# A change to a kernel

A Trainium2 kernel in raw Bass. Each change is traced through the code before it is run; then its result is given, and at the end why.

## The inputs

The reference program's inputs, by name, type and shape:

~~~text
L0_attn_x: float32 [4, 512, 1024]
L0_attn_w_qkv: float32 [1536, 1024]
L0_attn_b_qkv: float32 [1536]
L0_attn_w_o: float32 [1024, 1024]
L0_attn_b_o: float32 [1024]
L0_ffn_gate_w: float32 [8, 1024]
L0_ffn_base_w: float32 [1024, 1024]
L0_ffn_base_b: float32 [1024]
L0_ffn_lora_A: float32 [8, 16, 1024]
L0_ffn_lora_B: float32 [8, 1024, 16]
~~~

## The kernel

This version passes the check below. Parts that the changes do not touch are left out, as marked.

~~~python
from contextlib import ExitStack
import concourse.bass as bass
from concourse import mybir
F32 = mybir.dt.float32
F32R = mybir.dt.float32r
ALU = mybir.AluOpType
ACT = mybir.ActivationFunctionType
AX_X = mybir.AxisListType.X
P = 128
D = 1024
KC = D // P
BATCH, SEQ = 4, 512
NT = BATCH * SEQ // P
TT = SEQ // P
HEADS, KV, HD = 32, 8, 32
REP = HEADS // KV
NG = BATCH * KV
EXP, RANK = 8, 16
ER = EXP * RANK
AGW = EXP + ER
FW = AGW + D
EPS = 1e-5
SCALING = 2.0
INV_SQRT_HD = float(HD) ** -0.5
HALF = 512
MASKED = -1.0e30
OUT_SPLIT = (KC + 1) * D
FFN_COLS = [(0, AGW + 256), (AGW + 256, 384), (AGW + 640, 384)]
PAIRS = 5
QCOLS = 2 * PAIRS * P
VD = KV * HD
QKV = QCOLS + VD
USES = PAIRS + 2
EVACS = 4 * PAIRS + TT
KROWS = 3 * HD
XRING = 3
SLOTS = 4
PIECE = 384
NPIECE = OUT_SPLIT // PIECE
WO_LOADS = 8
WO_LOAD = OUT_SPLIT // WO_LOADS
ROWS = [(0, (0, 1, 2, 3)), (1, (0, 1)), (1, (2, 3))] + [(qb, (h,)) for qb in (2, 3) for h in range(REP)]
NR = len(ROWS)
SCORES = [(kc, qb) for kc in range(TT) for qb in range(kc, TT)]
NS = len(SCORES)
# ... lines 46 to 51 left out
def ring_units():
    step = [("R", 0), ("R", 1), ("R", 2), ("T", 0)] + [("R", i) for i in range(3, NR)]
    units = [("R", 0, i, i % 2) for i in range(NR)]
    for n in range(-1, NG):
        for at, (kind, i) in enumerate(step):
            group = n + 2 if kind == "R" else n + 1
            if group < NG:
                units.append((kind, group, i, (NR + at) % 2 if n < 0 else at % 3))
# ... lines 60 to 64 left out
    at = [u[:3] for u in RING].index(unit)
# ... lines 66 to 72 left out
def wait(eng, sem, value):
    if value > 0:
        eng.wait_ge(sem, value)
# ... lines 76 to 79 left out
    return t if p < TT and t < NT else None
def final_cols(t):
    return [slice(0, HALF), slice(HALF, D)] if t == NT - 1 else [slice(0, D)]
def build(nc, x, w_qkv, b_qk, b_v, w_out, b_o, w_ffn, b_ffn, cos_t, sin_t, ident_h, causal_h, before_h, out):
    q_scratch = nc.dram_tensor("q_scratch", [BATCH, PAIRS - 1, 2, 2, P, SEQ], F32).ap()
# ... lines 85 to 90 stand in the diff
        start = arena_at + 128
        limit = arena_at + arena_bytes
        def sem(name):
            return ctx.enter_context(nc.semaphore(name))
        class Map:
            def __init__(self, at, size=None):
                self.at = at
                self.end = limit if size is None else at + size
            def __call__(self, name, shape, dtype=F32):
                size = mybir.dt.size(dtype)
                for n in shape[1:]:
                    size *= n
                t = nc.alloc_sbuf_tensor_at(name, shape, dtype, offset=self.at)
                self.at += -(-size // 32) * 32
                assert self.at <= self.end, (name, self.at - self.end)
                return t
        m = Map(start)
# ... lines 108 to 110 left out
        ones = m("ones", [P, HD])
        ln_st = [m(f"ln_st{j}", [P, 2, 6]) for j in range(LN)]
        ln_mv = [m(f"ln_mv{j}", [P, 2]) for j in range(LN)]
        ln_rs = [m(f"ln_rs{j}", [P, 1]) for j in range(LN)]
        ln_nm = [m(f"ln_nm{j}", [P, 1]) for j in range(LN)]
# ... lines 116 to 122 stand in the diff
        shift_h = [m(f"shift_h{j}", [REP * TT, P], F32R) for j in range(2)]
        shift_l = [m(f"shift_l{j}", [REP * TT, P], F32R) for j in range(2)]
        b_at = m.at
        b_size = 2 * KC * QKV * 4
        c_at = b_at + b_size
        cd_size = 2 * KC * SEQ * 4
        d_at = c_at + cd_size
        e_at = d_at + cd_size
        e_size = XRING * D * 4
        f_at = e_at + e_size
        m = Map(b_at, b_size)
# ... lines 134 to 136 left out
        wq_raw = Map(wq_l_at)("wq_raw", [P, KC, QKV])
        xt_h, xt_l = [], []
        for j, at in enumerate((c_at, d_at)):
            m = Map(at, cd_size)
            xt_h.append(m(f"xt_h{j}", [P, KC, SEQ], F32R))
            xt_l.append(m(f"xt_l{j}", [P, KC, SEQ], F32R))
        m = Map(d_at, cd_size)
        x_first = [m(f"x_first{j}", [P, D]) for j in range(TT)]
        causal = m("causal", [P, P])
        m = Map(e_at, e_size)
        x_ring = [m(f"x_ring{j}", [P, D]) for j in range(XRING)]
        m = Map(f_at)
        cos_sb = m("cos_sb", [P, SEQ])
        sin_sb = m("sin_sb", [P, SEQ])
        turn = [m(f"turn{j}", [P, 2, 2, SEQ]) for j in range(2)]
        turn_h = [m(f"turn_h{j}", [P, 2, SEQ], F32R) for j in range(2)]
# ... lines 153 to 156 left out
        m = Map(b_at, b_size)
        wo_h = m("wo_h", [P, OUT_SPLIT], F32R)
        wo_l_at = m.at
        wo_l = m("wo_l", [P, OUT_SPLIT], F32R)
        wo_raw = Map(wo_l_at)("wo_raw", [P, OUT_SPLIT])
        bo_row = m("bo_row", [P, D])
        bf_row = m("bf_row", [P, D])
        sums_at = m.at
        key_sum = [m(f"key_sum{j}", [P, 2, REP, P]) for j in range(2)]
# ... lines 166 to 168 left out
        m = Map(c_at, cd_size)
        for s in range(SLOTS):
            if s == SLOTS - 1:
                m = Map(e_at + SPILL, e_size - SPILL)
            q_t.append(m(f"q_t{s}", [P, REP, SEQ], F32R))
            k_t.append(m(f"k_t{s}", [P, SEQ], F32R))
        m = Map(d_at, cd_size + SPILL)
        prob = [m("prob0", [P, NS, REP, P])]
# ... lines 177 to 193 stand in the diff
        x1_last = Map(m.at)("x1_2", [P, D])
        after_x1 = m.at + D * 4
        wf_at |= {4: after_x1, 2: after_x1 + 2 * FW * 4, 3: e_at + SPILL, 6: f_rest, 7: f_at, 5: f_at + 2 * FW * 4}
        wf_h = [Map(wf_at[c])(f"wf_h{c}", [P, FW], F32R) for c in range(KC)]
        wf_l = [Map(wf_at[c] + FW * 4)(f"wf_l{c}", [P, FW], F32R) for c in range(KC)]
        wf_raw = [Map(wf_at[c] + FW * 4)(f"wf_raw{c}", [P, FW]) for c in range(KC)]
        m = Map(x1_at, 2 * D * 4)
        x1 = [m(f"x1_{j}", [P, D]) for j in range(2)] + [x1_last]
        m = Map(sums_at, 2 * D * 4)
# ... lines 203 to 211 stand in the diff
        equal = m("equal", [P, EXP, EXP])
        low = m("low", [P, EXP, RANK])
        low_h = m("low_h", [P, P], F32R)
        low_l = m("low_l", [P, P], F32R)
        logit = m("logit", [P, EXP])
# ... lines 217 to 222 left out
        bank = [ctx.enter_context(nc.psum_tensor(f"bank{i}", [P, HALF], F32)) for i in range(8)]
# ... lines 224 to 256 left out
        shift_hi = sem("shift_hi")
        shift_sb = sem("shift_sb")
        shift_loaded = [sem(f"shift_loaded{s}") for s in range(SLOTS)]
        score_ps = sem("score_ps")
        prob_ready = sem("prob_ready")
# ... lines 262 to 275 stand in the diff
        o_ps = sem("o_ps")
        y_step = sem("y_step")
        y_scale = sem("y_scale")
        y_norm = sem("y_norm")
        xt2_ps = sem("xt2_ps")
# ... lines 281 to 296 left out
        PROJECTED = 2 * USES * BATCH
        ALL_PAIRS = PAIRS * BATCH
# ... lines 299 to 303 left out
        def pairs_stored(eng, last):
            for j in range(2):
                eng.wait_ge(qk_stored[j], 32 * ((last - j) // 2 + 1))
# ... lines 307 to 309 left out
        def xt_bank(t, h):
            return bank[2 * t + h] if t < TT else bank[h]
        def row_bank(n, i):
            return bank[RING_BANK["R", n, i]]
        def shift_bank(n):
            return bank[RING_BANK["T", n, 0]]
        @block.sync
        def _(sp):
# ... lines 318 to 321 left out
            def load_x(t):
                r = (t - TT) % XRING
                wait(sp, xt_ps, t - XRING + 1 if t >= TT + XRING else 0)
# ... lines 325 to 334 left out
            sp.dma_start(bias_v[:], b_v[0].partition_broadcast(P)).then_inc(row_loaded, 16)
# ... lines 336 to 339 left out
            def store_pair(b, p):
                k = PAIRS * b + p
                j = k % 2
                dst = q_scratch[b, p] if p < PAIRS - 1 else k_scratch[b]
                sp.wait_ge(rope_hi, 2 * k + 2)
                sp.dma_start(dst[0].rearrange("r p t -> p r t"), turn_h[j][:].bitcast(F32)).then_inc(qk_stored[j], 16)
                sp.wait_ge(rope_lo, 2 * k + 2)
                sp.dma_start(dst[1].rearrange("r p t -> p r t"), turn[j][:, :, 1, :]).then_inc(qk_stored[j], 16)
# ... lines 348 to 350 left out
            def load_group(n):
                b, g = n // KV, n % KV
                s = n % SLOTS
                if n < SLOTS - 1:
                    sp.wait_ge(proj_ps, 2 * USES * (BATCH - 1))
                elif n == SLOTS - 1:
                    sp.wait_ge(xt_ps, NT)
                else:
                    sp.wait_ge(score_ps, NS * (n - SLOTS + 1))
                pairs_stored(sp, PAIRS * b + PAIRS - 1)
                cols = slice(REP * SEQ * (g % 2), REP * SEQ * (g % 2) + REP * SEQ)
                q = q_scratch[b, g // 2].rearrange("l r (d h) t -> (l r d) (h t)", d=HD // 2)
                k = k_scratch[b].rearrange("l r (d h) t -> (l r d) (h t)", d=HD // 2)[:, SEQ * g:SEQ * g + SEQ]
                q_dst = q_t[s][:].rearrange("p h t -> p (h t)").bitcast(F32)
                k_dst = k_t[s][:].bitcast(F32)
                sp.dma_start(q_dst[0:2 * HD, :], q[:, cols]).then_inc(qk_loaded[s], 16)
                sp.dma_start(q_dst[2 * HD:KROWS, :], q[0:HD, cols]).then_inc(qk_loaded[s], 16)
                sp.dma_start(k_dst[0:HD, :], k[0:HD, :]).then_inc(qk_loaded[s], 16)
                sp.dma_start(k_dst[HD:KROWS, :], k[:, :]).then_inc(qk_loaded[s], 16)
            def load_v(b):
                if b < 2:
                    sp.wait_ge(proj_ps, PROJECTED)
                else:
                    sp.wait_ge(pv_ps, KV * (b - 1))
                for j in range(2):
                    sp.wait_ge(v_stored[j], 16 * TT // 2 * (b + 1))
                src = v_scratch.rearrange("(b t) p c -> b p t c", t=TT)[b]
                sp.dma_start(v_sb[b % 2][:], src).then_inc(v_loaded[b % 2], 16)
            def load_shift(n):
                s = n % SLOTS
                sp.wait_ge(shift_sb, n + 1)
                for i, part in enumerate((shift_h, shift_l)):
                    dst = q_t[s][KROWS + i:KROWS + i + 1, :, :].bitcast(F32)
                    sp.dma_start(dst, part[n % 2][:].bitcast(F32)).then_inc(shift_loaded[s], 16)
            def load_out(i):
                cols = slice(WO_LOAD * i, WO_LOAD * (i + 1))
                sp.wait_ge(proj_ps, PROJECTED)
                sp.dma_start(wo_raw[:, cols], w_out[:, cols]).then_inc(wo_loaded[i], 16)
# ... lines 389 to 394 stand in the diff
                        for n in range(SLOTS):
                            load_group(n)
                    store_pair(b, p)
                    t = tile_after(b, p)
                    if t is not None and t + XRING < NT:
                        load_x(t + XRING)
                    if b == BATCH - 1 and p == 3:
# ... lines 402 to 406 left out
            load_v(0)
            load_out(0)
            def load_ffn(c):
                sp.dma_start(wf_raw[c][:], w_ffn[:, c, :]).then_inc(wf_loaded[c], 16)
# ... lines 411 to 428 stand in the diff
                        sp.wait_ge(att_stored[j], 16 * (NG // 2))
                elif t >= X1:
                    sp.wait_ge(z_step, 9 * (t - X1) + 9)
                sp.dma_start(x1[t % X1][:], x[t]).then_inc(res_loaded[t % X1], 16)
# ... lines 433 to 440 stand in the diff
                    load_out(n)
                if n == WO_LOADS:
                    sp.dma_start(bo_row[:], b_o[0].partition_broadcast(P)).then_inc(late_loaded, 16)
                    sp.dma_start(bf_row[:], b_ffn[0].partition_broadcast(P)).then_inc(late_loaded, 16)
                if n == WO_LOADS + 2:
                    pairs_stored(sp, ALL_PAIRS - 1)
                    for j in range(2):
                        sp.wait_ge(v_stored[j], 16 * NT // 2)
                    load_ffn(6)
                if n + SLOTS < NG:
# ... lines 451 to 457 stand in the diff
                if n == NG - 2:
                    sp.wait_ge(score_ps, NS * (NG - 1))
                    load_ffn(1)
            sp.wait_ge(pv_ps, NG - 1)
            sp.wait_ge(den_ps, NG - 1)
            load_ffn(4)
            load_ffn(2)
            sp.wait_ge(score_ps, NS * NG)
            load_ffn(3)
            sp.dma_start(before[:], before_h[0].partition_broadcast(P)).then_inc(late_loaded, 16)
            sp.wait_ge(pv_ps, NG)
# ... lines 469 to 478 stand in the diff
                    sp.dma_start(out[t][:, cols], z[:, cols]).then_inc(out_stored, 16)
# ... lines 480 to 485 stand in the diff
                        load_res(t + 2)
            sp.wait_ge(out_stored, 16 * (NT + 1))
        @block.gpsimd
        def _(pool):
            def scale_and_shift(j, count, before_it):
                nc.gpsimd.tensor_tensor(ln_rs[j][:], ln_ve[j][:], minus_half[:], ALU.pow).then_inc(count, 1)
                pool.wait_ge(count, before_it + 1)
                nc.gpsimd.tensor_tensor(ln_nm[j][:], ln_mm[j][:], ln_rs[j][:], ALU.mult).then_inc(count, 1)
# ... lines 494 to 496 left out
            def rope_pair(b, p):
# ... lines 498 to 501 left out
                nc.gpsimd.tensor_tensor(r[:, 0, 0, :], r[:, 0, 0, :], r[:, 0, 1, :], ALU.subtract
# ... lines 503 to 505 left out
                for i in range(2):
                    pool.wait_ge(rope_hi, 2 * k + i + 1)
                    nc.gpsimd.tensor_tensor(r[:, i, 1, :], r[:, i, 0, :], h[:, i, :].bitcast(F32), ALU.subtract
# ... lines 509 to 513 left out
            for b in range(BATCH):
# ... lines 515 to 521 left out
            def mask(n, kc):
                i = FIRST[kc]
                pool.wait_ge(prob_ready, NS * n + i + 1)
                block_of = prob[n % 2][:, i, :, :]
                nc.gpsimd.affine_select(out=block_of, in_=block_of, compare_op=ALU.is_ge, fill=0.0, base=0,
                                        pattern=[[0, REP], [1, P]], channel_multiplier=-1).then_inc(prob_masked, 1)
            def add_keys(n, i, total, a, b):
                pool.wait_ge(prob_ready, NS * n + b + 1)
                if i < 2:
                    wait(pool, den_ps, n - 1)
# ... lines 532 to 535 left out
            def piece_lo(i):
                cols = slice(PIECE * i, PIECE * (i + 1))
                pool.wait_ge(wo_hi, i + 1)
                nc.gpsimd.tensor_tensor(wo_l[:, cols], wo_raw[:, cols], wo_h[:, cols].bitcast(F32), ALU.subtract
# ... lines 540 to 551 left out
            def scale_y(t):
                pool.wait_ge(y_step, 13 * t + 7)
                wait(pool, y_norm, 2 * t)
# ... lines 555 to 567 left out
        def _(act):
# ... lines 569 to 573 left out
            def transposed1(t):
                b, tt = t // TT, t % TT
                wait(act, proj_ps, 2 * USES * (b - 1))
                act.wait_ge(xt_ps, t + 1)
                for h in range(2):
                    last = nc.scalar.copy(xt_h[b % 2][:, 4 * h:4 * h + 4, P * tt:P * tt + P],
                                          xt_bank(t, h)[:].rearrange("p (c t) -> p c t", t=P))
                last.then_inc(xt_hi, 1)
            def wq_to_hi(c):
                act.wait_ge(wq_loaded[c], 16)
                nc.scalar.copy(wq_h[:, c, :], wq_raw[:, c, :]).then_inc(wq_hi, 1)
            def rope_to_hi(b, p):
# ... lines 586 to 588 left out
                for i in range(2):
                    act.wait_ge(rope_sum, 2 * k + i + 1)
                    nc.scalar.copy(turn_h[k % 2][:, i, :], turn[k % 2][:, i, 0, :]).then_inc(rope_hi, 1)
# ... lines 592 to 608 left out
            def shift_to_hi(n):
# ... lines 610 to 612 left out
                nc.scalar.copy(shift_h[n % 2][:], shift_bank(n)[0:REP * TT, 0:P]).then_inc(shift_hi, 1)
            for b in range(BATCH):
                for p in range(PAIRS):
# ... lines 616 to 619 left out
                    if b == BATCH - 1 and p == 2:
# ... lines 621 to 623 left out
            def piece_hi(i):
                cols = slice(PIECE * i, PIECE * (i + 1))
                act.wait_ge(wo_loaded[(PIECE * (i + 1) - 1) // WO_LOAD], 16)
                nc.scalar.copy(wo_h[:, cols], wo_raw[:, cols]).then_inc(wo_hi, 1)
            def exps(n, i):
                if i == 0:
                    wait(act, pv_ps, n - 1)
                    wait(act, den_ps, n - 1)
                    if n == 1:
                        pairs_stored(act, ALL_PAIRS - 1)
                        for j in range(2):
                            act.wait_ge(v_stored[j], 16 * NT // 2)
                act.wait_ge(score_ps, NS * n + i + 1)
                nc.scalar.activation(prob[n % 2][:, i, :, :].rearrange("p h q -> p (h q)"),
# ... lines 638 to 655 stand in the diff
                exps(n, 1)
# ... lines 657 to 662 stand in the diff
                if n == NG - 5:
                    split_ffn(0)
            def normalise_y(t):
                act.wait_ge(y_scale, 4 * t + 2)
                nc.scalar.activation(y[:], y[:], ACT.Identity, bias=ln_nm[0][:], scale=ln_rs[0][:]
                                     ).then_inc(y_norm, 1)
# ... lines 669 to 672 left out
            def transposed2(t):
                act.wait_ge(xt2_ps, t + 1)
                for h in range(2):
                    nc.scalar.copy(xt2_h[:, 4 * h:4 * h + 4, :].rearrange("p c t -> p (c t)"), bank[2 + h][:]
# ... lines 677 to 680 left out
            def low_to_sbuf(t):
                act.wait_ge(low_ps, t + 1)
                nc.scalar.copy(low_h[:], bank[7][:, 0:P]).then_inc(low_hi, 1)
            def normalise_z(t):
                act.wait_ge(z_scale, 2 * t + 2)
                for cols in final_cols(t):
                    nc.scalar.activation(z[:, cols], z[:, cols], ACT.Identity, bias=ln_nm[1][:],
# ... lines 688 to 693 stand in the diff
            normalise_x1(0)
            split_ffn(5)
            split_ffn(6)
            transposed2(0)
            split_ffn(7)
            for t in range(NT + 1):
                if t == NT - 1:
                    low_to_sbuf(t - 1)
                if 1 <= t < NT:
                    transposed2(t)
                if t > 0:
# ... lines 705 to 714 stand in the diff
        @block.vector
        def _(dve):
            def statistics(src, j, count, before_it):
                for h in range(2):
                    nc.vector.bn_stats(ln_st[j][:, h, :], src[:, HALF * h:HALF * h + HALF]).then_inc(count, 1)
# ... lines 720 to 723 left out
                nc.vector.tensor_scalar(ln_mm[j][:], ln_mv[j][:, 0:1], -1.0, None, ALU.mult).then_inc(count, 1)
            def stats1(t):
                x_wait(dve, t)
                wait(dve, xn_ready, t - LN + 1)
                statistics(x_in(t), t % LN, ln1_step, 5 * t)
            def lo1(t):
                b, tt = t // TT, t % TT
                dve.wait_ge(xt_hi, t + 1)
                for h in range(2):
                    part = (slice(None), slice(4 * h, 4 * h + 4), slice(P * tt, P * tt + P))
                    last = nc.vector.tensor_tensor(
                        xt_l[b % 2][part], xt_bank(t, h)[:].rearrange("p (c t) -> p c t", t=P),
                        xt_h[b % 2][part].bitcast(F32), ALU.subtract)
                last.then_inc(xt_ready, 1)
            def wq_to_lo(c):
                dve.wait_ge(wq_hi, c + 1)
                nc.vector.tensor_tensor(wq_l[:, c, :], wq_raw[:, c, :], wq_h[:, c, :].bitcast(F32), ALU.subtract
                                        ).then_inc(wq_ready, 1)
            def rope_half(b, p, i):
# ... lines 743 to 746 left out
                half = bank[2 + 2 * (u % 3) + i]
                bias = bias_qk[:, 2 * p + i:2 * p + i + 1]
                dve.wait_ge(proj_ps, 2 * u + i + 1)
                for j, factor in enumerate((cos_sb, sin_sb) if i == 0 else (sin_sb, cos_sb)):
                    nc.vector.scalar_tensor_tensor(out=r[:, j, i, :], in0=half[:], scalar=bias, in1=factor[:],
                                                   op0=ALU.add, op1=ALU.mult).then_inc(evac, 1)
            def v_bias(t):
# ... lines 754 to 756 left out
                wait(dve, v_stored[t % 2], 16 * (t // 2))
                nc.vector.tensor_tensor(v_out[t % 2][:], bank[2 + 2 * (u % 3) + tt % 2][:, 0:VD], bias_v[:], ALU.add
                                        ).then_inc(evac, 1)
            def maxima(n, i):
# ... lines 761 to 763 left out
                if i == 0:
                    wait(dve, shift_ps, n - 1)
# ... lines 766 to 768 left out
            def shift_lo(n):
                dve.wait_ge(shift_hi, n + 1)
                nc.vector.tensor_tensor(shift_l[n % 2][:], shift_bank(n)[0:REP * TT, 0:P],
                                        shift_h[n % 2][:].bitcast(F32), ALU.subtract).then_inc(shift_sb, 1)
# ... lines 773 to 793 left out
            for b in range(BATCH - 1):
# ... lines 795 to 804 left out
            b = BATCH - 1
            dve.wait_ge(xt_ps, NT)
            dve.wait_ge(proj_ps, 2 * USES * (BATCH - 1))
            for slot in range(SLOTS):
                nc.vector.memset(k_t[slot][KROWS:P, :].bitcast(F32), 1.0).then_inc(k_ones, 1)
            for p in range(PAIRS):
                for i in range(2):
                    for c in range(KC):
                        for kind, n, j in primed_after(p, i, c):
                            if kind == "R":
                                maxima(n, j)
                            if (kind, n, j) == ("R", 1, 3):
                                shift_lo(0)
# ... lines 818 to 842 stand in the diff
                dve.wait_ge(o_ps, 2 * t + n + 1)
                cols = slice(HALF * n, HALF * n + HALF)
                nc.vector.tensor_tensor(y[:, cols], bank[n][:], bo_row[:, cols], ALU.add).then_inc(y_step, 1)
            def y_statistics(t):
                dve.wait_ge(y_step, 13 * t + 2)
                statistics(y, 0, y_step, 13 * t + 2)
            def residual1(t):
                s, r = 13 * t, t % X1
                dve.wait_ge(res_loaded[r], 16 * (t // X1) + 16)
                dve.wait_ge(y_norm, 2 * t + 1)
                nc.vector.tensor_tensor(x1[r][:], y[:], x1[r][:], ALU.add).then_inc(y_step, 1)
                dve.wait_ge(y_step, s + 8)
                statistics(x1[r], 0, y_step, s + 8)
            def lo2(t):
                for h in range(2):
                    dve.wait_ge(xt2_hi, 2 * t + h + 1)
                    part = slice(4 * h, 4 * h + 4)
                    nc.vector.tensor_tensor(
                        xt2_l[:, part, :].rearrange("p c t -> p (c t)"), bank[2 + h][:],
                        xt2_h[:, part, :].rearrange("p c t -> p (c t)").bitcast(F32), ALU.subtract
                        ).then_inc(xt2_ready, 1)
            def gate(t):
# ... lines 865 to 868 left out
                step(nc.vector.tensor_copy(logit[:], bank[4][:, 0:EXP]))
                dve.wait_ge(gate_step, s + 1)
                mine = logit[:].unsqueeze(2).broadcast_to([P, EXP, EXP])
                other = logit[:].unsqueeze(1).broadcast_to([P, EXP, EXP])
# ... lines 873 to 876 left out
                step(nc.vector.tensor_tensor(equal[:], equal[:], before[:], ALU.mult))
# ... lines 878 to 883 left out
                step(nc.vector.scalar_tensor_tensor(out=gate_w[:], in0=rank[:], scalar=1.5, in1=gate_e[:],
                                                    op0=ALU.is_lt, op1=ALU.mult))
# ... lines 886 to 888 left out
                step(nc.vector.reciprocal(gate_r[:], gate_s[:]))
                dve.wait_ge(gate_step, s + 10)
                step(nc.vector.tensor_scalar(gate_w[:], gate_w[:], gate_r[:], SCALING, ALU.mult, ALU.mult))
                dve.wait_ge(gate_step, s + 11)
                wait(dve, low_ps, t)
                step(nc.vector.tensor_tensor(low[:], bank[4][:, EXP:AGW].rearrange("p (e r) -> p e r", r=RANK),
                                             gate_w[:].unsqueeze(2).broadcast_to([P, EXP, RANK]), ALU.mult))
            def low_lo(t):
                dve.wait_ge(low_hi, t + 1)
                nc.vector.tensor_tensor(low_l[:], bank[7][:, 0:P], low_h[:].bitcast(F32), ALU.subtract
                                        ).then_inc(low_ready, 1)
            def ffn_sum(t):
                s = 9 * t
                dve.wait_ge(lora_ps, t + 1)
                wait(dve, out_stored, 16 * t)
                for b, (at, w) in enumerate(FFN_COLS):
                    lo = max(at, AGW)
                    cols = slice(lo - AGW, at + w - AGW)
                    nc.vector.tensor_tensor(z[:, cols], bank[4 + b][:, lo - at:w], bf_row[:, cols], ALU.add
# ... lines 908 to 910 left out
            def residual2(t):
                for i, cols in enumerate(final_cols(t)):
                    dve.wait_ge(z_norm, t + 1 + i)
                    nc.vector.tensor_tensor(z[:, cols], z[:, cols], x1[t % X1][:, cols], ALU.add).then_inc(z_step, 1)
            def split_ffn(i):
                c = FFN_ORDER[i]
                dve.wait_ge(wf_hi, i + 1)
                nc.vector.tensor_tensor(wf_l[c][:], wf_raw[c][:], wf_h[c][:].bitcast(F32), ALU.subtract
                                        ).then_inc(wf_ready, 1)
            for n in range(NG):
                after = n + 2 < NG
                def maxima_of(*units):
                    if after:
                        for i in units:
                            maxima(n + 2, i)
# ... lines 926 to 948 stand in the diff
                    split_ffn(1)
# ... lines 950 to 959 stand in the diff
            split_ffn(4)
            split_ffn(5)
            split_ffn(6)
            project_bias(1, 0)
            lo2(0)
            split_ffn(7)
            for t in range(NT + 1):
                if t == NT - 1:
                    low_lo(t - 1)
                if 1 <= t < NT:
                    lo2(t)
                if t > 0:
# ... lines 972 to 988 stand in the diff
                    gate(t)
        @block.tensor
        def _(pe):
            mm = nc.tensor.matmul
            def product(dst, a_h, a_l, w_h, w_l, start, stop):
                mm(dst, a_h, w_h, start=start, stop=False, skip_group_check=True)
                mm(dst, a_l, w_h, start=False, stop=False, skip_group_check=True)
                return mm(dst, a_h, w_l, start=False, stop=stop, skip_group_check=True)
            def transpose1(t):
# ... lines 998 to 1000 left out
                for c in range(KC):
                    last = nc.tensor.transpose(xt_bank(t, c // 4)[:, P * (c % 4):P * (c % 4) + P],
                                               x_in(t)[:, P * c:P * c + P], ident[:])
                last.then_inc(xt_ps, 1)
            def project_chunk(b, p, i, c):
                cols = slice(P * (2 * p + i), P * (2 * p + i) + P)
                dst = bank[2 + 2 * ((USES * b + p) % 3) + i]
                return product(dst[:], wq_h[:, c, cols], wq_l[:, c, cols], xt_h[b % 2][:, c, :], xt_l[b % 2][:, c, :],
                               c == 0, c == KC - 1)
            def project_pair(b, p):
# ... lines 1011 to 1013 left out
                wait(pe, evac, evacs(u - 2) if u >= 3 else 0)
                for i in range(2):
                    for c in range(KC):
                        last = project_chunk(b, p, i, c)
                        if c == KC - 1:
                            last.then_inc(proj_ps, 1)
                        if b == BATCH - 1:
# ... lines 1021 to 1025 left out
            def project_v(b, tt):
# ... lines 1027 to 1030 left out
                for c in range(KC):
                    last = product(bank[2 + 2 * (u % 3) + tt % 2][:, 0:VD], xt_h[b % 2][:, c, rows],
                                   xt_l[b % 2][:, c, rows], wq_h[:, c, QCOLS:QKV], wq_l[:, c, QCOLS:QKV],
                                   c == 0, c == KC - 1)
                last.then_inc(proj_ps, 1)
            def ring_free(kind, n, i):
                before_it = ring_before((kind, n, i))
                if before_it is None:
                    wait(pe, evac, EVACS * BATCH if n >= 2 else 0)
                elif before_it[0] == "R":
# ... lines 1041 to 1043 left out
            def row_scores(n, i):
# ... lines 1045 to 1053 left out
                dst = row_bank(n, i)
                for at, h in enumerate(heads):
                    mm(dst[:, w * at:w * at + w], q_t[s][0:KROWS, h, P * qb:P * qb + P], k_t[s][0:KROWS, 0:w],
                       start=(at == 0), stop=False, skip_group_check=True)
                diagonal = dst[:, 0:len(heads) * w].rearrange("p (h k) -> p h k", k=w)[:, :, P * qb:w]
                mm(diagonal, ident_r[:], causal_r[:].unsqueeze(1).broadcast_to([P, len(heads), P]), start=False,
                   stop=True, skip_group_check=True).then_inc(row_ps, 1)
            def shift_transpose(n):
                pe.wait_ge(row_max, NR * (n + 1))
                ring_free("T", n, 0)
                nc.tensor.transpose(shift_bank(n)[0:REP * TT, 0:P], neg_max[n % 2][:].rearrange("p h b -> p (h b)"),
                                    ident[:]).then_inc(shift_ps, 1)
            def scores(n, i):
                s = n % SLOTS
                if i == 0:
                    pe.wait_ge(shift_loaded[s], 32 * (n // SLOTS + 1))
                    if n == 0:
                        pe.wait_ge(k_ones, SLOTS)
                        pe.wait_ge(evac, EVACS * BATCH)
                wait(pe, prob_ready, NS * n + i - 2)
                kc, qb = SCORES[i]
                mm(bank[3 + (NS * n + i) % 3][:].rearrange("p (h q) -> p h q", q=P),
                   k_t[s][0:KROWS + 2, P * kc:P * kc + P], q_t[s][0:KROWS + 2, :, P * qb:P * qb + P],
                   start=True, stop=True, skip_group_check=True).then_inc(score_ps, 1)
            def weigh(n, kc):
                b, g = n // KV, n % KV
                if kc == 0:
                    wait(pe, att_ready, n)
                    pe.wait_ge(v_loaded[b % 2], 16 * (b // 2) + 16)
                first, last_of = FIRST[kc], FIRST[kc] + TT - kc
                pe.wait_ge(prob_ready, NS * n + last_of)
                pe.wait_ge(prob_masked, TT * n + kc + 1)
                for h in range(REP):
                    last = mm(bank[6][HD * h:HD * h + HD, P * kc:SEQ].rearrange("p (b q) -> p b q", q=P),
                              v_sb[b % 2][:, kc, HD * g:HD * g + HD], prob[n % 2][:, first:last_of, h, :],
                              start=(kc == 0), stop=(kc == TT - 1), skip_group_check=True)
                if kc == TT - 1:
                    last.then_inc(pv_ps, 1)
# ... lines 1092 to 1098 stand in the diff
                        what, at, w = ((p[:, 0:2, h, :], 0, 2), (total[:, :, h, :], 2, 2),
                                       (p[:, FIRST[1]:FIRST[1] + 1, h, :], 1, 1),
                                       (p[:, FIRST[2]:FIRST[3] + 1:2, h, :], 2, 2))[i]
                        last = mm(bank[7][HD * h:HD * h + HD, P * at:P * (at + w)].rearrange("p (b q) -> p b q", q=P),
                                  ones[:], what, start=(i == 0), stop=(i == 3), skip_group_check=True)
                last.then_inc(den_ps, 1)
# ... lines 1105 to 1108 left out
            for c in range(KC):
                pe.wait_ge(wq_ready, c + 1)
                for p in range(3):
                    for i in range(2):
                        last = project_chunk(0, p, i, c)
                        if c == KC - 1:
                            last.then_inc(proj_ps, 1)
# ... lines 1116 to 1124 left out
            for b in range(1, BATCH - 1):
# ... lines 1126 to 1131 left out
            b = BATCH - 1
# ... lines 1133 to 1136 left out
            def project_out(t, n):
                if n == 0:
                    pe.wait_ge(at_ready, t + 1)
                    if t == 0:
                        pe.wait_ge(row_max, NR * NG)
                        pe.wait_ge(shift_sb, NG)
                        pe.wait_ge(wo_ready, NPIECE)
# ... lines 1144 to 1154 stand in the diff
                    scores(n, i)
                if kind == "R" and n + 2 < NG:
                    row_scores(n + 2, i)
                if kind == "T" and n + 1 < NG:
                    shift_transpose(n + 1)
                if kind == "V" and n > 0:
                    weigh(n - 1, i)
                if kind == "D" and n > 0:
                    denominators(n - 1)
            for n in range(NG + 1):
                for what in order:
# ... lines 1166 to 1170 left out
            def transpose2(t):
                pe.wait_ge(y_norm, 2 * t + 2)
                wait(pe, xt2_ready, 2 * t)
                for c in range(KC):
                    last = nc.tensor.transpose(bank[2 + c // 4][:, P * (c % 4):P * (c % 4) + P],
                                               y[:, P * c:P * c + P], ident[:])
                last.then_inc(xt2_ps, 1)
            def ffn(t):
                wait(pe, z_step, 9 * (t - 1) + 3)
                for b, (at, w) in enumerate(FFN_COLS):
                    for i, c in enumerate(FFN_ORDER):
# ... lines 1182 to 1185 left out
                        last = product(bank[4 + b][:, 0:w], xt2_h[:, c, :], xt2_l[:, c, :], wf_h[c][:, at:at + w],
                                       wf_l[c][:, at:at + w], i == 0, False)
                    last.then_inc(ffn_ps, 1)
            def transpose_low(t):
                pe.wait_ge(gate_step, 12 * t + 12)
                wait(pe, low_ready, t)
                nc.tensor.transpose(bank[7][:, 0:P], low[:].rearrange("p e r -> p (e r)"), ident[:]).then_inc(low_ps, 1)
            def lora(t):
                pe.wait_ge(low_ready, t + 1)
                for b, (at, w) in enumerate(FFN_COLS):
                    lo = max(at, AGW)
                    cols = slice(KC * D + lo - AGW, KC * D + at + w - AGW)
                    last = product(bank[4 + b][:, lo - at:w], low_h[:], low_l[:], wo_h[:, cols], wo_l[:, cols],
                                   False, True)
                last.then_inc(lora_ps, 1)
# ... lines 1201 to 1219 left out
def kernel(L0_attn_x, L0_attn_w_qkv, L0_attn_b_qkv, L0_attn_w_o, L0_attn_b_o, L0_ffn_gate_w, L0_ffn_base_w,
# ... lines 1221 to 1225 left out
    order = []
    for p in range(PAIRS):
        for i in range(2):
            heads = [8 * p + h for h in range(8)]
            order.append(np.array([h * HD + 2 * d + i for d in range(HD // 2) for h in heads]))
    order = np.concatenate(order)
    v_order = (HEADS + KV) * HD + np.arange(VD)
# ... lines 1233 to 1235 left out
    w_qkv = by_partition(arr["L0_attn_w_qkv"][np.concatenate([order, v_order])].T)
    w_o = by_partition(arr["L0_attn_w_o"].T).reshape(P, KC * D)
    lora_b = arr["L0_ffn_lora_B"].transpose(0, 2, 1).reshape(ER, D)
    w_ffn = np.concatenate([arr["L0_ffn_gate_w"].T, arr["L0_ffn_lora_A"].reshape(ER, D).T, arr["L0_ffn_base_w"].T], 1)
    inv = np.float32(1.0) / np.float32(10000.0) ** (np.arange(0, HD, 2, dtype=np.float32) / np.float32(HD))
    ang = np.arange(SEQ, dtype=np.float32)[:, None] * inv[None, :].astype(np.float32)
    cos, sin = np.cos(ang).astype(np.float32), np.sin(ang).astype(np.float32)
    def table(t):
        return np.ascontiguousarray(np.repeat(t.T, P // (HD // 2), axis=0))
    inputs = {
        "x": np.ascontiguousarray(arr["L0_attn_x"].reshape(NT, P, D)),
        "w_qkv": w_qkv,
        "b_qk": np.ascontiguousarray(arr["L0_attn_b_qkv"][order].reshape(2 * PAIRS, P).T),
# ... lines 1249 to 1260 left out
    aps = [nc.dram_tensor(k, v.shape, mb.dt.from_np(v.dtype), kind="ExternalInput").ap() for k, v in inputs.items()]
    out = nc.dram_tensor("out", (NT, P, D), mb.dt.float32, kind="ExternalOutput").ap()
    build(nc, *aps, out)
    result = run_bass_kernel_spmd(nc, [inputs], core_ids=[0])
    return result.results[0]["out"].reshape(BATCH, SEQ, D)
~~~

## The check

Each version is built for the chip and then run in the instruction-level simulator with its race detector on. The run must end, and the outputs must be finite and agree with the reference within bounds. A version can fail by a data race, a semaphore race, a deadlock, NaN or inf, wrong values, a read of memory that it has not written, or a refusal by the build. The simulator fills memory that was never written with NaN and refuses most reads of bytes that still belong to an earlier tile.

## Change 1, to the kernel above

~~~diff
--- before.py
+++ after.py
@@ -85,6 +85,8 @@
     k_scratch = nc.dram_tensor("k_scratch", [BATCH, 2, 2, P, SEQ], F32).ap()
     v_scratch = nc.dram_tensor("v_scratch", [NT, P, VD], F32).ap()
     att_scratch = nc.dram_tensor("att_scratch", [BATCH, KV, P, SEQ], F32).ap()
+    den_scratch = nc.dram_tensor("den_scratch", [BATCH, KV, REP, SEQ], F32).ap()
+    inv_scratch = nc.dram_tensor("inv_scratch", [BATCH, KV, REP, SEQ], F32).ap()
     with ExitStack() as ctx:
         arena_bytes, arena_at = 212800, 16512
         ctx.enter_context(nc.sbuf_tensor("arena", [P, arena_bytes], mybir.dt.uint8))
@@ -116,7 +118,6 @@
         ln_ve = [m(f"ln_ve{j}", [P, 1]) for j in range(LN)]
         ln_mm = [m(f"ln_mm{j}", [P, 1]) for j in range(LN)]
         minus_half = m("minus_half", [P, 1])
-        den_r = m("den_r", [P, SEQ // HD])
         bias_qk = m("bias_qk", [P, 2 * PAIRS])
         bias_v = m("bias_v", [P, VD])
         neg_max = [m(f"neg_max{j}", [P, REP, TT]) for j in range(2)]
@@ -177,17 +178,16 @@
         m = Map(m.at + SPILL, cd_size + SPILL)
         y = m("y", [P, D])
         x1_at = m.at
-        den_t = m("den_t", [P, SEQ])
-        den_i = m("den_i", [P, SEQ])
+        den_sb = m("den_sb", [P, SEQ])
         att = [m(f"att{j}", [P, SEQ]) for j in range(2)]
         m = Map(f_at, f_size)
         prob.append(m("prob1", [P, NS, REP, P]))
         f_rest = m.at
-        at_h, at_l, at_raw = [], [], []
+        den_c = Map(f_rest + 2 * FW * 4)("den_c", [P, P])
         m = Map(c_at, cd_size)
-        at_h.append(m("at_h0", [P, KC, P], F32R))
-        at_raw.append(Map(m.at)("at_raw0", [P, KC, P]))
-        at_l.append(m("at_l0", [P, KC, P], F32R))
+        at_h = m("at_h", [P, KC, P], F32R)
+        den_first = Map(m.at)("den_first", [P, KC, P])
+        at_l = m("at_l", [P, KC, P], F32R)
         wf_at = {0: m.at, 1: m.at + 2 * FW * 4}
         m = Map(m.at + 4 * FW * 4, c_at + cd_size - m.at - 4 * FW * 4)
         z = m("z", [P, D])
@@ -203,9 +203,8 @@
         xt2_h = m("xt2_h", [P, KC, P], F32R)
         xt2_l = m("xt2_l", [P, KC, P], F32R)
         m = Map(v_at, 2 * D * 4)
-        at_raw.append(Map(m.at)("at_raw1", [P, KC, P]))
-        at_l.append(m("at_l1", [P, KC, P], F32R))
-        at_h.append(m("at_h1", [P, KC, P], F32R))
+        at_raw = m("at_raw", [P, KC, P])
+        den_i = m("den_i", [P, KC, P])
         m = Map(e_at + SPILL + 2 * FW * 4, e_size - SPILL - 2 * FW * 4)
         before = m("before", [P, EXP, EXP])
         later = m("later", [P, EXP, EXP])
@@ -262,14 +261,20 @@
         prob_masked = sem("prob_masked")
         prob_summed = sem("prob_summed")
         den_ps = sem("den_ps")
-        den_step = sem("den_step")
+        den_ready = sem("den_ready")
+        den_stored = sem("den_stored")
+        den_loaded = sem("den_loaded")
+        inverted = sem("inverted")
+        inv_stored = sem("inv_stored")
         pv_ps = sem("pv_ps")
         att_ready = sem("att_ready")
         att_stored = [sem(f"att_stored{j}") for j in range(2)]
         wf_loaded = [sem(f"wf_loaded{c}") for c in range(KC)]
         wf_hi = sem("wf_hi")
         wf_ready = sem("wf_ready")
-        att_loaded = [sem(f"att_loaded{j}") for j in range(2)]
+        att_loaded = sem("att_loaded")
+        inv_loaded = sem("inv_loaded")
+        att_scaled = sem("att_scaled")
         res_loaded = [sem(f"res_loaded{j}") for j in range(X1)]
         at_hi = sem("at_hi")
         at_ready = sem("at_ready")
@@ -389,6 +394,16 @@
             def store_att(n):
                 sp.wait_ge(att_ready, n + 1)
                 sp.dma_start(att_scratch[n // KV, n % KV], att[n % 2][:]).then_inc(att_stored[n % 2], 16)
+            def store_den(n):
+                sp.wait_ge(den_ready, n + 1)
+                sp.dma_start(den_scratch[n // KV, n % KV], den_sb[0:P:HD, :]).then_inc(den_stored, 16)
+            def load_sums(b):
+                sp.wait_ge(den_stored, 16 * KV * (b + 1))
+                wait(sp, inv_stored, 16 * b)
+                sp.dma_start(den_c[:], den_scratch[b].rearrange("g h (a c) -> (g h a) c", c=P)).then_inc(den_loaded, 16)
+            def store_inverses(b):
+                sp.wait_ge(inverted, b + 1)
+                sp.dma_start(inv_scratch[b].rearrange("g h (a c) -> (g h a) c", c=P), den_c[:]).then_inc(inv_stored, 16)
             for b in range(BATCH):
                 for p in range(PAIRS):
                     if b == BATCH - 1 and p == 0:
@@ -411,18 +426,29 @@
             def load_att(t):
                 b = t // TT
                 if t == 0:
-                    sp.wait_ge(score_ps, NS * (NG - 3))
-                elif t == 1:
                     sp.wait_ge(pv_ps, KV * (BATCH - 1))
                 else:
-                    sp.wait_ge(o_ps, 2 * (t - 1))
+                    sp.wait_ge(at_ready, t)
                 for j in range(2):
                     sp.wait_ge(att_stored[j], 16 * KV // 2 * (b + 1))
                 src = att_scratch.rearrange("b g p (t c) -> b t p g c", c=P)[b, t % TT]
-                sp.dma_start(at_raw[t % 2][:], src).then_inc(att_loaded[t % 2], 16)
+                sp.dma_start(at_raw[:], src).then_inc(att_loaded, 16)
+            def load_inverses(t):
+                b = t // TT
+                if t == 0:
+                    sp.wait_ge(score_ps, NS * (NG - 3))
+                elif t == 1:
+                    sp.wait_ge(pv_ps, NG)
+                else:
+                    sp.wait_ge(att_scaled, t)
+                sp.wait_ge(inv_stored, 16 * (b + 1))
+                dst = den_first if t == 0 else den_i
+                for h in range(REP):
+                    src = inv_scratch[b, :, h, P * (t % TT):P * (t % TT) + P]
+                    sp.dma_start(dst[HD * h:HD * h + HD, :, :], src.partition_broadcast(HD)).then_inc(inv_loaded, 16)
             def load_res(t):
                 if t == 0:
-                    sp.wait_ge(att_ready, NG)
+                    sp.wait_ge(den_stored, 16 * NG)
                     sp.wait_ge(att_stored[0], 16 * (NG // 2))
                 elif t == 1:
                     for j in range(2):
@@ -433,8 +459,13 @@
             for n in range(NG):
                 if n + 1 < NG:
                     load_shift(n + 1)
+                if n >= KV and n % KV == 1:
+                    load_sums(n // KV - 1)
+                if n >= KV and n % KV == 2:
+                    store_inverses(n // KV - 1)
                 if n > 0:
                     store_att(n - 1)
+                    store_den(n - 1)
                 if n % KV == 0 and n // KV + 1 < BATCH:
                     load_v(n // KV + 1)
                 if 1 <= n < WO_LOADS:
@@ -451,7 +482,7 @@
                     load_group(n + SLOTS)
                 if n == NG - 4:
                     load_att(0)
-                    load_att(1)
+                    load_inverses(0)
                 if n == NG - 3:
                     sp.wait_ge(score_ps, NS * (NG - 2))
                     load_ffn(0)
@@ -469,10 +500,14 @@
             sp.wait_ge(den_ps, NG)
             load_ffn(5)
             load_ffn(7)
+            load_att(1)
+            load_inverses(1)
+            store_att(NG - 1)
+            store_den(NG - 1)
             load_res(0)
-            store_att(NG - 1)
             load_res(1)
             load_res(2)
+            load_sums(BATCH - 1)
             def store_out(t):
                 for i, cols in enumerate(final_cols(t)):
                     sp.wait_ge(z_step, 9 * t + 9 + i)
@@ -480,6 +515,9 @@
             for t in range(NT + 1):
                 if t + 2 < NT:
                     load_att(t + 2)
+                    load_inverses(t + 2)
+                if t == 2:
+                    store_inverses(BATCH - 1)
                 if t > 0:
                     store_out(t - 1)
                     if t + 2 < NT:
@@ -638,18 +676,22 @@
                                      bank[3 + (NS * n + i) % 3][:], ACT.Exp, scale=INV_SQRT_HD
                                      ).then_inc(prob_ready, 1)
             def split_att(t):
-                act.wait_ge(att_loaded[t % 2], 16 * (t // 2) + 16)
-                if t == 1:
-                    act.wait_ge(pv_ps, NG)
-                wait(act, o_ps, 2 * (t - 1))
-                nc.scalar.copy(at_h[t % 2][:], at_raw[t % 2][:]).then_inc(at_hi, 1)
+                act.wait_ge(att_scaled, t + 1)
+                wait(act, o_ps, 2 * t)
+                nc.scalar.copy(at_h[:], at_raw[:]).then_inc(at_hi, 1)
             def split_ffn(i):
                 c = FFN_ORDER[i]
                 act.wait_ge(wf_loaded[c], 16)
                 nc.scalar.copy(wf_h[c][:], wf_raw[c][:]).then_inc(wf_hi, 1)
+            def copy_values(n):
+                act.wait_ge(pv_ps, n + 1)
+                wait(act, att_stored[n % 2], 16 * (n // 2))
+                nc.scalar.copy(att[n % 2][:], bank[6][:]).then_inc(att_ready, 1)
+            def copy_sums(n):
+                act.wait_ge(den_ps, n + 1)
+                wait(act, den_stored, 16 * n)
+                nc.scalar.copy(den_sb[:], bank[7][:]).then_inc(den_ready, 1)
             for n in range(NG):
-                if n == NG - 2:
-                    split_att(0)
                 if n == NG - 1:
                     split_ffn(1)
                 exps(n, 0)
@@ -657,6 +699,12 @@
                 if n + 1 < NG:
                     shift_to_hi(n + 1)
                 for i in range(2, NS):
+                    if i == 4 and n == NG - 2:
+                        split_att(0)
+                    if i == 5 and n > 0:
+                        copy_values(n - 1)
+                    if i == 7 and n > 0:
+                        copy_sums(n - 1)
                     exps(n, i)
                     if i == 5 and 1 <= n <= NPIECE:
                         piece_hi(n - 1)
@@ -688,6 +736,8 @@
                                          scale=ln_rs[1][:]).then_inc(z_norm, 1)
             split_ffn(2)
             split_att(1)
+            copy_values(NG - 1)
+            copy_sums(NG - 1)
             normalise_y(0)
             split_ffn(3)
             split_ffn(4)
@@ -705,10 +755,11 @@
                     if t != NT - 1:
                         low_to_sbuf(t - 1)
                     normalise_z(t - 1)
+                if t + 1 < NT:
+                    normalise_y(t + 1)
                 if t + 2 < NT:
                     split_att(t + 2)
                 if t + 1 < NT:
-                    normalise_y(t + 1)
                     normalise_x1(t + 1)
                 if t < NT:
                     gate(t)
@@ -818,25 +869,17 @@
                     rope_half(b, p, i)
             for t in range(TT * b, TT * b + TT):
                 v_bias(t)
-            def turn_denominators(n):
-                dve.wait_ge(den_ps, n + 1)
-                nc.vector.transpose(den_t[:], bank[7][:]).then_inc(den_step, 1)
-            def invert_denominators(n):
-                dve.wait_ge(den_step, 3 * n + 1)
-                nc.vector.reciprocal(den_r[:], den_t[:, 0:SEQ:HD]).then_inc(den_step, 1)
-            def spread_inverses(n):
-                dve.wait_ge(den_step, 3 * n + 2)
-                nc.vector.transpose(den_i[:].rearrange("p (b c) -> p b c", c=HD),
-                                    den_r[:].unsqueeze(2).broadcast_to([P, SEQ // HD, HD])).then_inc(den_step, 1)
-            def quotient(n):
-                dve.wait_ge(den_step, 3 * n + 3)
-                dve.wait_ge(pv_ps, n + 1)
-                wait(dve, att_stored[n % 2], 16 * (n // 2))
-                nc.vector.tensor_tensor(att[n % 2][:], bank[6][:], den_i[:], ALU.mult).then_inc(att_ready, 1)
+            def invert_sums(b):
+                dve.wait_ge(den_loaded, 16 * (b + 1))
+                nc.vector.reciprocal(den_c[:], den_c[:]).then_inc(inverted, 1)
+            def scale_att(t):
+                dve.wait_ge(att_loaded, 16 * (t + 1))
+                dve.wait_ge(inv_loaded, 16 * REP * (t + 1))
+                nc.vector.tensor_tensor(at_raw[:], at_raw[:], (den_first if t == 0 else den_i)[:], ALU.mult
+                                        ).then_inc(att_scaled, 1)
             def split_att(t):
                 dve.wait_ge(at_hi, t + 1)
-                nc.vector.tensor_tensor(at_l[t % 2][:], at_raw[t % 2][:], at_h[t % 2][:].bitcast(F32), ALU.subtract
-                                        ).then_inc(at_ready, 1)
+                nc.vector.tensor_tensor(at_l[:], at_raw[:], at_h[:].bitcast(F32), ALU.subtract).then_inc(at_ready, 1)
             def project_bias(t, n):
                 if n == 0:
                     wait(dve, xt2_ps, t)
@@ -926,23 +969,15 @@
                 maxima_of(0, 1, 2)
                 if n + 1 < NG:
                     shift_lo(n + 1)
-                maxima_of(3)
-                if n > 0:
-                    turn_denominators(n - 1)
-                maxima_of(4)
-                if n > 0:
-                    invert_denominators(n - 1)
-                maxima_of(5)
-                if n > 0:
-                    spread_inverses(n - 1)
+                maxima_of(3, 4, 5)
+                if n >= KV and n % KV == 2:
+                    invert_sums(n // KV - 1)
                 if n == NG - 2:
                     dve.wait_ge(late_loaded, 16 * N_LATE)
                     split_ffn(0)
+                    scale_att(0)
                     split_att(0)
-                maxima_of(6, 7)
-                if n > 0:
-                    quotient(n - 1)
-                maxima_of(8, 9, 10)
+                maxima_of(6, 7, 8, 9, 10)
                 if n == NG - 2:
                     project_bias(0, 0)
                 if n == NG - 1:
@@ -950,10 +985,7 @@
                     project_bias(0, 1)
                     y_statistics(0)
             split_ffn(2)
-            turn_denominators(NG - 1)
-            invert_denominators(NG - 1)
-            spread_inverses(NG - 1)
-            quotient(NG - 1)
+            scale_att(1)
             split_att(1)
             residual1(0)
             split_ffn(3)
@@ -972,17 +1004,21 @@
                     if t != NT - 1:
                         low_lo(t - 1)
                     ffn_sum(t - 1)
+                if t > 0 and t + 1 < NT:
+                    project_bias(t + 1, 0)
+                if t + 2 < NT:
+                    scale_att(t + 2)
                 if t + 1 < NT:
-                    if t > 0:
-                        project_bias(t + 1, 0)
                     project_bias(t + 1, 1)
                     y_statistics(t + 1)
                 if t > 0:
                     residual2(t - 1)
+                if t + 1 < NT:
+                    residual1(t + 1)
                 if t + 2 < NT:
                     split_att(t + 2)
-                if t + 1 < NT:
-                    residual1(t + 1)
+                if t == 1:
+                    invert_sums(BATCH - 1)
                 if t == 0:
                     dve.wait_ge(late_loaded, 16 * (N_LATE + 1))
                 if t < NT:
@@ -1092,7 +1128,7 @@
             def denominators(n):
                 pe.wait_ge(prob_masked, TT * n + TT)
                 pe.wait_ge(prob_summed, 3 * n + 3)
-                wait(pe, den_step, 3 * n - 2)
+                wait(pe, den_ready, n)
                 p, total = prob[n % 2], key_sum[n % 2]
                 for i in range(4):
                     for h in range(REP):
@@ -1144,11 +1180,11 @@
                 wait(pe, y_step, 13 * (t - 1) + n + 1)
                 for c in range(KC):
                     cols = slice(D * c + HALF * n, D * c + HALF * n + HALF)
-                    last = product(bank[n][:], at_h[t % 2][:, c, :], at_l[t % 2][:, c, :], wo_h[:, cols],
+                    last = product(bank[n][:], at_h[:, c, :], at_l[:, c, :], wo_h[:, cols],
                                    wo_l[:, cols], c == 0, c == KC - 1)
                 last.then_inc(o_ps, 1)
-            order = ("S0 R0 S1 R1 R2 V0 T S2 R3 D S3 R4 V1 S4 R5 V2 S5 R6 V3 "
-                     "S6 R7 S7 R8 S8 R9 S9 R10").split()
+            order = ("S0 R0 R1 V0 S1 R2 T S2 R3 V1 S3 R4 R5 V2 S4 R6 V3 S5 R7 S6 R8 D "
+                     "S7 R9 S8 R10 S9").split()
             def step2(n, what):
                 kind, i = what[0], int(what[1:] or 0)
                 if kind == "S" and n < NG:
~~~

### Trace

1. The hunks, in order.
- DRAM: `den_scratch` and `inv_scratch`, both [4,8,4,512].
- Small tiles: `den_r` goes.
- d area: `den_t`/`den_i` become `den_sb` (2048 B) followed by `att`. `den_c` (512 B) sits at `f_rest + 2*FW*4`. `at_h`/`at_l` become single, with `den_first` over `at_l`.
- v area: `at_raw` and a new `den_i`.
- Semaphores: `den_step` is replaced by `den_ready`, `den_stored`, `den_loaded`, `inverted`, `inv_stored`; `att_loaded` is single; `inv_loaded` and `att_scaled` are new.
- SP: `store_den`, `load_sums`, `store_inverses`, `load_inverses`, with changed waits in `load_att` and `load_res(0)`.
- ACT: `copy_values`, `copy_sums`, later `split_att` positions, `normalise_y` moved ahead.
- DVE: the denominator chain and `quotient` go; `invert_sums` and `scale_att` come in.
- PE: `den_ready` wait, single `at_h`/`at_l`, new `order`.

2. Values first. `denominators` uses `ones` of 32 columns into `bank[7][HD*h...]`, so head h's sum is repeated on partitions 32h..32h+31. `den_sb[0:P:HD, :]` takes partitions 0, 32, 64, 96: shape [4,512], equal to `den_scratch[b,g]`. The partition step is in dim 0, where the DMA page puts partitions. The reshape `"g h (a c) -> (g h a) c"` gives 8·4·4 = 128 rows of 128 and is contiguous in DRAM. The inverses return by the same view. `load_inverses` reads `inv_scratch[b, :, h, ...]` [8,128], broadcast to 32 partitions: [32,8,128] into `dst[HD*h:HD*h+HD]`. `at_raw` is [p,g,c] with p = 32h+d, so each element meets its own (g,h,q). The product matches the old quotient.

3. `den_c`: is it overlapped? FW = 1160, so `wf_h[6]`/`wf_l[6]` take 9280 B from `f_rest`, and `den_c` starts exactly after them, at f_at + 20480 + 9280 = f_at + 29760. `wf` 7 and 5 end at f_at + 18560. The shown early f tiles total 28672 B; lines 153 to 156 are left out, so what else stood there is not shown. The stores of the rotary and V tiles could be live. `load_sums(0)` at n=9 follows `den_stored >= 128`, which needs `den_ready`. ACT reaches that only after `exps(1,0)` has waited for `pairs_stored(act, ALL_PAIRS - 1)` and all `v_stored`. The old readers are therefore finished. The top of the arena cannot be summed from the print; `den_r` gives a little back.

4. `den_sb` and `att` against `x1`. `x1[0]` now covers `den_sb` and `att[0]`; `x1[1]` covers `att[1]` and free bytes. `load_res(0)` waits for `den_stored` 16·32 and `att_stored[0]` 256, all sixteen even groups. `load_res(1)` waits for both `att_stored`. Both overlays are covered.

5. `den_first` lies at c_at+4096..8192, inside `q_t[0]`. Slot 0's last group is 28. `load_inverses(0)` waits for `score_ps` 290, groups 0..28. `at_h` is written after `att_scaled`, hence after that load. `scale_att(0)` reads `den_first`; DVE `split_att(0)` then writes `at_l` after `at_hi`, which follows `att_scaled`. So the overwrite waits for the read.

6. `at_raw` and `den_i` over the v area. If `at_raw` lies on `v_sb[0]`, its last batch is 2, and `pv_ps` 24 covers groups 0..23. `den_i` is first written at t=1 after `pv_ps` 32. The left-out placement of `v_sb` is not printed, but the 8192 B and old waits fit this. For t=2, `load_att(2)` waits for `at_ready` 2: both ACT's and DVE's reads of the old `at_raw` are over. `load_inverses(2)` waits for `att_scaled` 2. The same holds at t=15.

7. Shared semaphores. Could `inv_loaded >= 64` be met by tile 1's increments? `load_inverses(1)` follows `pv_ps` 32. `weigh(31,0)` waits for `att_ready` 31, made by `copy_values(30)`, and ACT passed `split_att(0)` before that, waiting for `att_scaled` 1, which is after DVE's wait of 64. Later loads wait for `att_scaled`. `att_loaded` is serial through `at_ready`. `den_stored` is serial because `copy_sums(n)` waits for 16n; `inv_stored` because `load_sums(b)` waits for 16b. No mixed count remains.

8. PSUM. `weigh(n,0)` waits for `att_ready` n and `denominators(n)` for `den_ready` n, so PE never writes bank 6 or 7 under ACT's copy. `transpose_low(0)` also uses bank 7: it waits for `gate(0)`, which needs the feed-forward result, hence `xt2`, hence `x1[0]`, loaded after `den_stored` 512. The copy of group 31 is over.

9. The new `order`, at n=1, 10 and 31. V3 stands after S4, which needs `prob_ready` only through exps(n,1). ACT's wait for `pv_ps` before `exps(n,5)` is thus satisfiable. D stands after S6 (needs exps 3), and ACT waits for it before `exps(n,7)`. `denominators(n-1)` needs `den_ready` n-1, from ACT iteration n-1. `R0 R1 R2 T R3` keeps `ring_units`' sequence. V0 before S1 needs only masks of group n-1. At n=10, SP issues `load_shift(11)` before `store_inverses(0)`; DVE's `invert_sums(0)` needs `load_sums(0)` from SP's n=9. `copy_sums(9)` needs `store_den(8)`, also from n=9. No cycle appears.

10. ACT at n=30: `split_att(0)` at i=4 waits for `att_scaled` 1. DVE gets there after `shift_lo(31)`, made by T and ACT's `shift_to_hi` before i=2, and SP's loads come from n=28. PE's call of `project_out(0, .)` is in left-out lines 1166 to 1170. Were it in step 30 before S3 it would block; its wait `shift_sb` NG already places it after T there. The printed lines show no such place, and DVE takes `project_bias(0,1)` only at n=31.

11. The tail. SP issues `load_att(1)` and `load_inverses(1)` before `store_att(31)`. ACT's `split_att(1)` precedes `copy_values(31)` and needs `att_scaled` 2 plus `o_ps` 2. Nothing printed in `project_out(0, .)` needs `att_ready` 32. `load_res(0)` follows the stores, and `residual1(0)` comes after DVE's `split_att(1)`.

12. The tile loop at t=0: `scale_att(2)` needs SP's t=0 loads, which need `at_ready` 2 and `att_scaled` 2. ACT does `normalise_y(1)`, then `split_att(2)` (`o_ps` 4, already needed by the statistics), then `normalise_x1(1)`. DVE does `residual1(1)`, then `split_att(2)`; these orders agree. PE reads `at_h` of tile t+1 before `o_ps` lets ACT rewrite it, and `at_l` follows through `at_hi`. At t=1 `invert_sums(3)` runs; SP stores at t=2; `load_inverses(12)` at t=10 waits for `inv_stored` 64. At t=15 no further tile is loaded.

13. Operands: ACT reads PSUM and writes SBUF fp32; DVE's `reciprocal` is in place over one identical range; `scale_att` takes two SBUF inputs starting at partition 0. All are legal by the memory rules.

14. Nothing printed fails. The riskiest access is the single `at_h`/`at_l` pair, closed by `wait(act, o_ps, 2 * t)`. The residual risk is a hang from the hidden place of `project_out(0, .)` in PE's step loop. The forecast is that the version passes.

Verdict before the run: it passes the check (chance of passing: 83 in 100).

### Result

The version passed the check. It also gave the right result on a Trainium2 chip.

## Why change 1 passed

A near version deadlocked:

~~~text
DeadlockException: Deadlock detected!
simulate(): machine quiescent with 11 timeline(s) still parked — deadlock:
  Core 0: ACT waits for DVE, DVE waits for ACT.
  Core 0: ACT is stuck at I-3278 (TensorCopy, kernel.py:681): att_scaled (Sem190) is 0 and must be >= 1. DVE I-4824 (TensorTensor, kernel.py:878) would add 1, but comes 4 instructions after I-4818, where DVE is stuck; 15 more instructions would add to it.
  Core 0: DVE is stuck at I-4818 (TensorTensor, kernel.py:822): shift_hi (Sem158) is 31 and must be >= 32. ACT I-3287 (TensorCopy, kernel.py:651) would add 1, but comes 5 instructions after I-3278, where ACT is stuck.
[cut]
~~~

From that version to this one:

~~~diff
--- before.py
+++ after.py
@@ -693,6 +693,4 @@
                 nc.scalar.copy(den_sb[:], bank[7][:]).then_inc(den_ready, 1)
             for n in range(NG):
-                if n == NG - 2:
-                    split_att(0)
                 if n == NG - 1:
                     split_ffn(1)
@@ -702,4 +700,6 @@
                     shift_to_hi(n + 1)
                 for i in range(2, NS):
+                    if i == 4 and n == NG - 2:
+                        split_att(0)
                     if i == 5 and n > 0:
                         copy_values(n - 1)
~~~

The easiest place to break was ACT's `split_att(0)`. It now waits on DVE's `att_scaled`, and DVE runs `scale_att(0)` in iteration n = 30, after `shift_lo(31)`, which waits for `shift_hi` 32. ACT makes that 32nd increment in `shift_to_hi(31)`, in its own iteration 30. ACT runs in program order, so `split_att(0)` must come later. `if i == 4 and n == NG - 2:` puts it inside the `i` loop, after `shift_to_hi(n + 1)`.

The near version called `split_att(0)` at the head of iteration 30, before `exps(n, 0)`. Its message shows the cycle: ACT stuck at I-3278 with `att_scaled` 0 of 1; DVE stuck at I-4818 with `shift_hi` 31 of 32; ACT's I-3287, which would add the missing one, comes 5 instructions after I-3278.

The base kernel had the call at that early place safely, because its `split_att(0)` waited on `att_loaded`, a load by SP, and directly on nothing from DVE. The rule comes from the code's waits and the message, with the PSUM page's statement that the ScalarE and VectorE queues are strict FIFO.

The trace in hindsight. The forecast was right. Step 10 decided it: it put ACT's `split_att(0)` at i = 4, behind `shift_to_hi` before i = 2, and `scale_att(0)` after `shift_lo(31)`. The near version lacked the first of these orders. Step 14 ranked the single `at_h`/`at_l` pair as riskiest; the near run broke at step 10's place.

Step 9 is false in "V0 before S1 needs only masks of group n-1": `weigh(n-1, 0)` also waits for `att_ready` n-1, `v_loaded` and `prob_ready`. The conclusion stands, since `copy_values(n-2)` runs in ACT iteration n-1.

Steps 3, 6 and 10 rested on left-out lines: the other f tiles and arena top, the place of `v_sb`, and the call of `project_out(0, .)`. The pass settles that the build fits and that this call does not hang.

To carry over. When an operand's preparation moves to another engine, so that an existing call now waits on that engine, check that everything that engine waits for first and that comes from the caller, directly or through other engines, is issued by the caller ahead of the call, in the exact iteration where the call stands.
